# A change to a kernel

A Trainium2 kernel in raw Bass. Each change is traced through the code before it is run; then its result is given, and at the end why.

## The inputs

From the reference program:

~~~python
kernel_name = 'mk_flamingo_gated_d1_seqx_r4_e39b7e'
~~~

The reference program's inputs, by name, type and shape:

~~~text
x: float32 [8, 512, 256]
ctx_1024: float32 [8, 1601, 256]
g_xattn: float32 [1]
g_ffn: float32 [1]
L0_xattn_Wq: float32 [256, 256]
L0_xattn_Wk: float32 [256, 256]
L0_xattn_Wv: float32 [256, 256]
L0_xattn_Wo: float32 [256, 256]
L0_ffn_router_w: float32 [8, 256]
L0_ffn_w1: float32 [8, 256, 1024]
L0_ffn_w2: float32 [8, 1024, 256]
~~~

## The kernel

This version passes the check below. Parts that the changes do not touch are left out, as marked.

~~~python
from contextlib import ExitStack
import numpy as np
import concourse.bass as bass
from concourse import mybir
ALU = mybir.AluOpType
ACT = mybir.ActivationFunctionType
AX = mybir.AxisListType
F32 = mybir.dt.float32
BF16 = mybir.dt.bfloat16
I32 = mybir.dt.int32
U32 = mybir.dt.uint32
SP_ENGINE = mybir.EngineType.SP
DVE_ENGINE = mybir.EngineType.DVE
P = 128
B, N, D = 8, 512, 256
L = 1601
H = 16
DH = D // H
E, HID = 8, 1024
EPS = 1e-5
PLAN_STEPS = 17
KC = D // P
NT = N // P
LT = (L + P - 1) // P
GH = 4
G = H // GH
STEPS = G * LT
UNITS = 2 * STEPS
RING = 4
SLOTS = 3
K_PART = (0, 0, 0, 1, 1, 1, 2, 2)
Q_PART = (0, 1, 2, 0, 1, 2, 0, 1)
BLOCKS = len(K_PART)
KCHUNK = 4
KCOLS = [(L * i) // KCHUNK for i in range(KCHUNK + 1)]
KCMAX = max(KCOLS[i + 1] - KCOLS[i] for i in range(KCHUNK))
CHUNKS = KC + KC * KCHUNK
VF = (LT + 1) // 2
TOKENS = B * N
ROW = D + 2
BLK = 128
PAD_ROWS = N + BLK
REGION = TOKENS + BLK
SPARE = E * REGION
NBLK = (2 * TOKENS) // BLK + E - 1
HC = HID // P
LOADS = 16 * 2 * BLOCKS
FILL_AT = {
    1: ("next", "k", 0), 3: ("next", "k", 1), 4: ("tail", "o_turn", 3), 5: ("tail", "attn_turn", 1),
    7: ("tail", "out_proj", 0), 9: ("tail", "out_proj", 1), 11: ("next", "k", 2), 13: ("next", "k", 3),
    15: ("next", "k", 4), 16: ("cur", "o_turn", 0), 18: ("next", "k", 5), 19: ("tail", "row_turn", 0),
    20: ("tail", "row_turn", 1), 22: ("tail", "logits", 0), 24: ("next", "k", 6), 26: ("next", "k", 7),
    27: ("next", "x_turn", 0), 28: ("next", "x_turn", 1), 29: ("cur", "o_turn", 1), 31: ("next", "q", 0),
    33: ("next", "q", 1), 35: ("next", "v", 0), 37: ("next", "v", 1), 38: ("tail", "prefix", 0),
    40: ("next", "v", 2), 42: ("next", "v", 3), 44: ("next", "v", 4), 46: ("next", "v", 5),
    47: ("next", "v", 6), 48: ("cur", "attn_turn", 0), 49: ("cur", "o_turn", 2),
}
LAST_BATCH_FILL_AT = {**FILL_AT, 44: ("tail", "pads", 0)}
HALVED = ("k", "q", "v", "own_v", "out_proj")
LAST_V = (("v", VF - 1), ("own_v", VF - 1))
FIRST_BATCH_FILL_AT = {
    1: ("cur", "own_v", 3), 3: ("cur", "own_v", 4), 5: ("cur", "own_v", 5), 6: ("cur", "own_v", 6),
    11: ("next", "k", 0), 13: ("next", "k", 1), 15: ("next", "k", 2), 16: ("cur", "o_turn", 0),
    18: ("next", "k", 3), 20: ("next", "k", 4), 22: ("next", "k", 5), 24: ("next", "k", 6), 26: ("next", "k", 7),
    27: ("next", "x_turn", 0), 28: ("next", "x_turn", 1), 29: ("cur", "o_turn", 1), 31: ("next", "q", 0),
    33: ("next", "q", 1), 35: ("next", "v", 0), 37: ("next", "v", 1), 39: ("next", "v", 2), 41: ("next", "v", 3),
    42: ("cur", "o_turn", 2), 44: ("next", "v", 4), 46: ("next", "v", 5), 47: ("next", "v", 6),
    48: ("cur", "attn_turn", 0),
}
EARLY = (("k", 0), ("k", 1), ("x_turn", 0), ("x_turn", 1), ("k", 2), ("q", 0), ("k", 3), ("k", 4), ("k", 5), ("k", 6),
         ("k", 7), ("q", 1), ("v", 0), ("v", 1), ("v", 2))
EARLY_SPLIT = [piece for piece in EARLY if piece[0] in ("k", "q")]
EARLY_COPIED = [piece for piece in EARLY if piece[0] not in ("k", "q")]
BANKS_EARLY = 8
WARM_TURNS = 24
ORDER = [KC + i for i in range(KC * KCHUNK)] + list(range(KC))
LOGITS = 22
ROUTE = 25
PLACE = 39
OUT = 9
STATS_X = (7, 11, 12, 13)
CENTRE_X = 17
class Iteration:
    def __init__(self, b, tail=True, cur=True, nxt=True):
        self.b, self.tail, self.cur, self.next = b, tail, cur, nxt
        has = {"tail": tail, "cur": cur, "next": nxt}
        self.ahead = nxt and not (b + 2 >= B)
        self.table = FIRST_BATCH_FILL_AT if b == 0 else LAST_BATCH_FILL_AT if b == B - 1 else FILL_AT
        order = [self.table[s] for s in sorted(self.table) if has[self.table[s][0]]]
        self.number = {(name, i): n for n, (_, name, i) in enumerate(order)}
        self.fills = len(order)
        full = len(FILL_AT)
        ahead = sum(1 for kind, _, _ in FILL_AT.values() if kind == "next")
        self.base = 0 if b == 0 else len(FIRST_BATCH_FILL_AT) + (b - 1) * full
    def fill(self, s):
        if s not in self.table:
            return None
        kind, name, i = self.table[s]
        return (name, i) if {"tail": self.tail, "cur": self.cur, "next": self.next}[kind] else None
    def halves(self, s):
        now, after = self.fill(s), self.fill(s + 1)
        begun = after and after[0] in HALVED and after not in LAST_V
        assert not (begun and now) or now[0] in HALVED
        if now:
            split = now[0] in HALVED and now not in LAST_V
            return [(now, (1,) if split else (0, 1))]
        return [(after, (0,))] if begun else []
    def chunk(self, name, i):
        c = i if name == "q" else KC + i
        return c, ORDER.index(c), columns(name, i)
    def made(self, name, i):
        return self.base + self.number[(name, i)] + 1
def columns(name, i):
    return N if name == "q" else KCOLS[i % KCHUNK + 1] - KCOLS[i % KCHUNK]
def over_batches(eng, run):
    run(Iteration(0, tail=False))
    for b in range(1, B - 1):
        run(Iteration(b))
    run(Iteration(B - 1, nxt=False))
def wait(eng, sem, value):
    if not (isinstance(value, int) and value <= 0):
        eng.wait_ge(sem, value)
def wait_apart(eng, sem, value, passed):
    eng.wait_ge(sem, value)
    eng.sem_inc(passed, 1)
class Chain:
    def __init__(self, eng, sem, before):
        self.eng, self.sem, self.n, self.any = eng, sem, before, False
    def __call__(self, ins):
        self.n, self.any = self.n + 1, True
        ins.then_inc(self.sem, 1)
    def settle(self):
        if self.any:
            self.eng.wait_ge(self.sem, self.n)
def in_turn(chain, steps):
    chain.settle()
    next(steps, None)
def rows_of(lt):
    return min(P, L - lt * P)
def attention_and_routing(nc, ctx, block, keep, x, ctx_t, g_xattn, g_ffn, wq_t, wk_t, wv_t, wo_t, router_t,
                          w1, w2, out, routed, q_parts_dram, k_parts_dram):
    ident, tri, ones, pad_row, plan = (keep[name] for name in ("ident", "tri", "ones", "pad_row", "plan"))
    w1_all, w2_all, pads_in, expert_in = (keep[name] for name in ("w1_all", "w2_all", "pads_in", "expert_in"))
    x_rows = x.rearrange("b (t p) c -> b p t c", p=P)
    out_rows = out[0:TOKENS, :].rearrange("(b t p) c -> b p t c", p=P, t=NT)
    ctx_rows = ctx_t.rearrange("b (k p) l -> b p k l", p=P)
    def sb(name, shape, dt=F32):
        return ctx.enter_context(nc.sbuf_tensor(name, shape, dt))
    def sem(name):
        return ctx.enter_context(nc.semaphore(name))
    def under(weights, at, shape, dt=F32):
        n = int(np.prod(shape)) * (2 if dt == BF16 else 4) // 4
        names = " ".join("abcdef"[0:len(shape)])
        flat = weights[:, at:at + n]
        return (flat.bitcast(dt) if dt != F32 else flat).rearrange(
            f"p ({names}) -> p {names}", **{"abcdef"[i]: n for i, n in enumerate(shape)})
# ... lines 157 to 215 left out
    EARLY_PART = 3 * N // 2
    half_tiles = [range(2 * half, 2 * half + 2) for half in range(2)]
    half_cols = [slice(half * N // 2, (half + 1) * N // 2) for half in range(2)]
    scores = ctx.enter_context(nc.psum_tensor("scores", [P, 2 * SLOTS, N], F32))
    acc = ctx.enter_context(nc.psum_tensor("acc", [P, N], F32))
    spare = ctx.enter_context(nc.psum_tensor("spare", [P, N], F32))
    def early_bank(n):
        return (*(scores[:, i, :] for i in range(2 * SLOTS)), spare[:, :], acc[:, :])[n % BANKS_EARLY]
    wq_in, wk_in, wv_in, wo_in = (sem(f"{w}_in") for w in ("wq", "wk", "wv", "wo"))
    gates_in = sem("gates_in")
# ... lines 226 to 264 left out
    place_step = sem("place_step")
    rows_out = sem("rows_out")
    x2_stored = sem("x2_stored")
    centred1 = sem("centred1")
# ... lines 269 to 287 left out
    pads_known = sem("pads_known")
    keep.update(room=room, projections=projections, q_stack=q_stack, parts=parts, row_t=row_t, scores=scores, spare=spare,
                plan_step=plan_step, rows_out=rows_out, x2_stored=x2_stored, last_placed=last_placed)
    passed_sp, passed_dve, passed_pool = (sem(f"passed_{e}") for e in ("sp", "dve", "pool"))
    ROUTE_STEPS, PLACE_STEPS = 25, 6
    DVE_SETUP = 6 + 2 * E
    def load_w1(eng, e):
        eng.dma_start(w1_all[:, e * KC * HID:(e + 1) * KC * HID].rearrange("p (k h) -> p k h", k=KC),
                      w1[e].rearrange("(k p) h -> p k h", p=P)).then_inc(expert_in[e], 16)
    def load_q_block(eng, arrived, b, g, blk):
        eng.dma_start(q_stack[slice(blk, P, BLOCKS), g, :, :],
                      q_parts_dram[b % 2, Q_PART[blk], g * GH * DH:(g + 1) * GH * DH, :].rearrange(
                          "(h c) n -> c h n", c=DH)).then_inc(arrived, 16)
    def load_k_block(eng, arrived, b, g, blk, cols=slice(0, L)):
        eng.dma_start(k_stack[slice(blk, P, BLOCKS), g, :, cols],
                      k_parts_dram[b % 2, K_PART[blk], g * GH * DH:(g + 1) * GH * DH, cols].rearrange(
                          "(h c) n -> c h n", c=DH)).then_inc(arrived, 16)
    def stacks_by(b, g):
        return b * LOADS - (LOADS if b > 0 and g == 0 else 0)
    HALFWAY = KCOLS[KCHUNK // 2]
    def store_early(eng, name, i):
        at = EARLY_SPLIT.index((name, i))
        eng.wait_ge(parts_ready, at + 1)
        if name == "q":
            eng.dma_start(q_parts_dram[0, :, i * P:(i + 1) * P, :].rearrange("s p n -> p s n"),
                          early_parts[:, at, :, :]).then_inc(early_stored[at], 16)
        else:
            m, i = i // KCHUNK, i % KCHUNK
            eng.dma_start(k_parts_dram[0, :, m * P:(m + 1) * P, KCOLS[i]:KCOLS[i + 1]].rearrange("s p n -> p s n"),
                          early_parts[:, at, :, 0:KCOLS[i + 1] - KCOLS[i]]).then_inc(early_stored[at], 16)
    def stored_early(eng, *pieces):
        for piece in pieces:
            eng.wait_ge(early_stored[EARLY_SPLIT.index(piece)], 16)
    @block.sync
    def _(sp):
        def store_parts(it, c):
            b = it.b
            sp.wait_ge(parts_ready, (b + 1) * CHUNKS + ORDER.index(c) + 1)
            if c < KC:
                sp.dma_start(q_parts_dram[(b + 1) % 2, :, c * P:(c + 1) * P, :].rearrange("s p n -> p s n"),
                             parts[:, c % 2, :, :]).then_inc(parts_stored[c % 2], 16)
            else:
                m, i = (c - KC) // KCHUNK, (c - KC) % KCHUNK
                n = KCOLS[i + 1] - KCOLS[i]
                sp.dma_start(k_parts_dram[(b + 1) % 2, :, m * P:(m + 1) * P, KCOLS[i]:KCOLS[i + 1]].rearrange("s p n -> p s n"),
                             parts[:, c % 2, :, 0:n]).then_inc(parts_stored[c % 2], 16)
        def load_stacks(b, g):
            for blk in range(BLOCKS):
                load_q_block(sp, stack_in[g], b, g, blk)
                load_k_block(sp, stack_in[g], b, g, blk)
        def load_x(it):
            sp.wait_ge(fill_taken, it.made("x_turn", 1))
            sp.dma_start(x_in[:, :, :], x_rows[it.b + 2]).then_inc(x_loaded, 16)
        def load_ctx(it):
            sp.wait_ge(fill_taken, it.made("v", VF - 1))
            sp.dma_start(ctx_sb[:, :, :], ctx_rows[it.b + 2]).then_inc(ctx_loaded, 16)
        def first():
            sp.dma_start(x_in[:, :, :], x_rows[0]).then_inc(x_loaded, 16)
            for c in range(KCHUNK):
                cols = slice(KCOLS[c], KCOLS[c + 1])
                sp.dma_start(ctx_sb[:, :, cols], ctx_rows[0][:, :, cols]).then_inc(early_ctx[c], 16)
            for w_sb, w, w_in in ((wv_sb, wv_t, wv_in), (wo_sb, wo_t, wo_in), (router_sb, router_t, wo_in)):
                sp.dma_start(w_sb[:, :, :], w.rearrange("(k p) n -> p k n", p=P)).then_inc(w_in, 16)
            for i in range(3):
                store_early(sp, "k", i)
            stored_early(sp, ("k", 0), ("k", 1))
            for blk in range(BLOCKS):
                load_k_block(sp, early_k_in[0], 0, 0, blk, slice(0, HALFWAY))
            store_early(sp, "k", 3)
            stored_early(sp, ("k", 2), ("k", 3))
            for blk in range(BLOCKS):
                load_k_block(sp, early_k_in[1], 0, 0, blk, slice(HALFWAY, L))
            stored_early(sp, ("q", 0))
            load_stacks(0, 1)
            sp.wait_ge(early_copied, KC)
            sp.dma_start(x_in[:, :, :], x_rows[1]).then_inc(x_loaded, 16)
# ... lines 364 to 389 left out
            if it.ahead:
                load_x(it)
            if it.next:
                stores = CHUNKS // 2 * 16
                store_parts(it, 0)
                wait_apart(sp, parts_stored[0], (b + 1) * stores, passed_sp)
                wait_apart(sp, parts_stored[1], (b + 1) * stores - 16, passed_sp)
                sp.wait_ge(scores_ready, b * UNITS + 2 * LT)
                load_stacks(b + 1, 0)
                store_parts(it, 1)
                wait_apart(sp, parts_stored[1], (b + 1) * stores, passed_sp)
                for g in range(1, G - 1):
                    sp.wait_ge(scores_ready, b * UNITS + (g + 1) * 2 * LT)
                    load_stacks(b + 1, g)
            if it.ahead:
                load_ctx(it)
        def load_w1_behind(group):
            for e in range(E):
                if min(G, -(-(e + 1) * KC * HID // (GH * L // 2))) == group:
                    load_w1(sp, e)
        def write_pads():
            sp.dma_start(routed[SPARE:SPARE + BLK, :], pad_row[:, :]).then_inc(pads_in, 16)
            sp.wait_ge(pads_known, 1)
            for e in range(E):
                at = nc.values_load(plan[0:1, e + 2 * NBLK:e + 2 * NBLK + 1], engines=[SP_ENGINE], min_val=0,
                                    max_val=SPARE - PAD_ROWS)
                sp.dma_start(routed[bass.ds(at, PAD_ROWS), :].rearrange("(k p) c -> p k c", p=P),
                             pad_row[:, :].unsqueeze(1).to_broadcast([P, PAD_ROWS // P, ROW])).then_inc(pads_in, 16)
        def last():
            b = B - 1
            for group in range(1, G + 1):
                sp.wait_ge(scores_ready, b * UNITS + group * 2 * LT)
                load_w1_behind(group)
                if group == G - 1:
                    write_pads()
            sp.wait_ge(vz_ready, B * STEPS)
            sp.wait_ge(pv_done, B * STEPS)
            for e in range(E):
                sp.dma_start(w2_all[:, e * HC * D:(e + 1) * HC * D].rearrange("p (k c) -> p k c", k=HC),
                             w2[e].rearrange("(k p) c -> p k c", p=P)).then_inc(expert_in[e], 16)
            sp.wait_ge(last_x2_ready, NT)
            sp.dma_start(out_rows[b], x2[:, :, :]).then_inc(x2_stored, 16)
        first()
        over_batches(sp, run)
        last()
        sp.wait_ge(x2_stored, B * 16)
    @block.tensor
    def _(pe):
        def turn_x(bank, i):
            for t in range(NT):
                mm = pe.transpose(bank[:, t * P:(t + 1) * P], x_in[:, t, i * P:(i + 1) * P], ident[:, :])
            return mm
        def project_q(bank, i, halves):
            for k in halves:
                mm = pe.matmul(bank[:, :], wq_sb[:, k, i * P:(i + 1) * P], x_t[:, k, :], start=(k == 0), stop=(k == KC - 1))
            return mm
        def project_k(bank, i, halves):
            m, c = i // KCHUNK, i % KCHUNK
            for k in halves:
                mm = pe.matmul(bank[:, 0:KCOLS[c + 1] - KCOLS[c]], wk_sb[:, k, m * P:(m + 1) * P],
                               ctx_sb[:, k, KCOLS[c]:KCOLS[c + 1]], start=(k == 0), stop=(k == KC - 1))
            return mm
        def project_v(bank, i, halves):
            for lt in (2 * i + h for h in halves if 2 * i + h < LT):
                r = rows_of(lt)
                for k in range(KC):
                    mm = pe.matmul(bank[0:r, (lt % 2) * D:(lt % 2 + 1) * D], ctx_sb[:, k, lt * P:lt * P + r],
                                   wv_sb[:, k, :], start=(k == 0), stop=(k == KC - 1))
            return mm
        def first():
            pe.wait_ge(constants, 1)
            for _ in range(WARM_TURNS):
                pe.transpose(acc[:, 0:P], ones[:, :], ident[:, :])
            for n, (name, i) in enumerate(EARLY):
                if n >= BANKS_EARLY:
                    before = EARLY[n - BANKS_EARLY]
                    if before in EARLY_SPLIT:
                        pe.wait_ge(early_split, EARLY_SPLIT.index(before) + 1)
                    else:
                        pe.wait_ge(early_copied, EARLY_COPIED.index(before) + 1)
                if (name, i) == ("k", 0):
                    pe.wait_ge(wk_in, 16)
                if name == "k" and i < KCHUNK:
                    pe.wait_ge(early_ctx[i], 16)
                if (name, i) == ("x_turn", 0):
                    pe.wait_ge(constants, 1)
                    pe.wait_ge(xn_ready, 2)
                if (name, i) == ("q", 0):
                    pe.wait_ge(wq_in, 16)
                    pe.wait_ge(early_copied, KC)
                if (name, i) == ("v", 0):
                    pe.wait_ge(wv_in, 16)
                bank = early_bank(n)
                if name == "k":
                    mm = project_k(bank, i, (0, 1))
                elif name == "q":
                    mm = project_q(bank, i, (0, 1))
                elif name == "v":
                    mm = project_v(bank, i, (0, 1))
                else:
                    mm = turn_x(bank, i)
                mm.then_inc(early_ready, 1)
        def fill(it, name, i, halves):
            b = it.b
            if 0 not in halves:
                pass
            elif name != "logits":
                wait(pe, fill_taken, it.made(name, i) - 1)
            if name == "x_turn":
                pe.wait_ge(xn_ready, 2 * (b + 2))
                mm = turn_x(spare, i)
            elif name == "q":
                mm = project_q(spare, i, halves)
            elif name == "k":
                if i == 0 and 0 in halves:
                    pe.wait_ge(ctx_loaded, (b + 1) * 16)
                mm = project_k(spare, i, halves)
            elif name in ("v", "own_v"):
                if (name, i) == ("own_v", len(EARLY_COPIED) - KC) and 0 in halves:
                    pe.wait_ge(early_copied, len(EARLY_COPIED))
                mm = project_v(spare, i, halves)
            elif name == "o_turn":
                pe.wait_ge(acc_taken, b * G + i + 1 if i < G - 1 else b * G)
                for t in range(NT):
                    mm = pe.transpose(spare[:, t * P:(t + 1) * P], o_acc[:, t * P:(t + 1) * P], ident[:, :])
            elif name == "attn_turn":
                for t in range(NT):
                    mm = pe.transpose(spare[:, t * P:(t + 1) * P], attn[:, t, i * P:(i + 1) * P], ident[:, :])
            elif name == "out_proj":
                if i == 0:
                    pe.wait_ge(wo_in, 32)
                for t in (2 * i + h for h in halves):
                    for k in range(KC):
                        mm = pe.matmul(spare[:, (t % 2) * D:(t % 2 + 1) * D], attn_t[:, k, t * P:(t + 1) * P],
                                       wo_sb[:, k, :], start=(k == 0), stop=(k == KC - 1))
            elif name == "row_turn":
                pe.wait_ge(rows_ready, 2 * b)
                for t in range(NT):
                    mm = pe.transpose(spare[:, t * P:(t + 1) * P], routed_rows[:, 0, t, i * P:(i + 1) * P], ident[:, :])
            elif name == "logits":
                for t in range(NT // 2, NT):
                    for k in range(KC):
                        mm = pe.matmul(spare[:, t * E:(t + 1) * E], row_t[:, k, t * P:(t + 1) * P],
                                       router_sb[:, k, :], start=(k == 0), stop=(k == KC - 1))
            elif name == "pads":
                mm = pe.matmul(spare[:, 0:E], ones[:, :], seen[:, :], start=True, stop=True)
            else:
                pe.wait_ge(route_step, b * ROUTE_STEPS)
                pe.matmul(spare[:, 0:NT * E], tri[:, :], chosen[:, :, :], start=True, stop=False)
                mm = pe.matmul(spare[:, 0:NT * E], ones[:, :], seen_at[:, :, :], start=False, stop=True)
            if 1 in halves:
                mm.then_inc(fill_ready, 1)
        def first_logits(it):
            pe.wait_ge(fill_taken, it.made("logits", 0) - 1)
            for t in range(NT // 2):
                for k in range(KC):
                    pe.matmul(spare[:, t * E:(t + 1) * E], row_t[:, k, t * P:(t + 1) * P],
                              router_sb[:, k, :], start=(k == 0), stop=(k == KC - 1))
        def unit_scores(b, s, p):
# ... lines 549 to 553 left out
                    pe.wait_ge(early_q_in, 16 * BLOCKS)
                    pe.wait_ge(early_k_in[0], 16 * BLOCKS)
            if b == 0 and g == 0 and p == 0 and lt == HALFWAY // P:
                pe.wait_ge(early_k_in[1], 16 * BLOCKS)
            wait(pe, exp_done, b * UNITS + (u - SLOTS + 1 if u >= SLOTS else (-1, 0, -2)[u]))
            if b == 0 and u < SLOTS:
                held = EARLY[u * 2 + 1 + BANKS_EARLY]
                if held in EARLY_SPLIT:
                    pe.wait_ge(early_split, EARLY_SPLIT.index(held) + 1)
                else:
                    pe.wait_ge(early_copied, EARLY_COPIED.index(held) + 1)
            for j in (2 * p, 2 * p + 1):
                r = rows_of(lt)
                mm = pe.matmul(scores[0:r, 2 * (u % SLOTS) + j % 2, :], k_stack[:, g, j, lt * P:lt * P + r],
                               q_stack[:, g, j, :], start=True, stop=True)
            mm.then_inc(scores_ready, 1)
        def weigh(b, s):
            lt = s % LT
            r = rows_of(lt)
            pe.wait_ge(vz_ready, b * STEPS + s + 1)
            if lt == 0:
                wait(pe, acc_taken, b * G + s // LT)
            for j in range(GH):
                mm = pe.matmul(acc[32 * j:32 * j + 32, :], vz[0:r, s % RING, j, :], probs[0:r, s % RING, j, :],
                               start=(lt == 0), stop=(lt == LT - 1))
            mm.then_inc(pv_done, 1)
        def run(it):
            for s in range(STEPS):
                if it.cur:
                    unit_scores(it.b, s, 0)
                for f, halves in it.halves(s):
                    fill(it, *f, halves)
                if it.tail and s == LOGITS - 1:
                    first_logits(it)
                if it.cur:
                    unit_scores(it.b, s, 1)
                if s >= 2 and it.cur:
                    weigh(it.b, s - 2)
                if s < 2 and it.tail:
                    weigh(it.b - 1, STEPS + s - 2)
        def last():
            b = B - 1
            fills = Iteration(b, nxt=False)
            def project(t, k):
                return pe.matmul(scores[:, 2 + (t + 2) % NT, 0:D], attn_t[:, k, t * P:(t + 1) * P], wo_sb[:, k, :],
                                 start=(k == 0), stop=(k == KC - 1))
            weigh(b, STEPS - 2)
            pe.wait_ge(fill_taken, fills.base + fills.fills)
            pe.wait_ge(exp_done, B * UNITS - 2)
            for t in half_tiles[0]:
                project(t, 0)
            weigh(b, STEPS - 1)
            pe.wait_ge(exp_done, B * UNITS)
            for t in half_tiles[1]:
                project(t, 0)
            for half in range(2):
                pe.wait_ge(acc_taken, B * G + half)
                for t in half_tiles[half]:
                    mm = pe.transpose(scores[:, half, t * P:(t + 1) * P], o_acc[:, t * P:(t + 1) * P], ident[:, :])
                mm.then_inc(last_o_turned, 1)
            for half in range(2):
                pe.wait_ge(last_attn_ready, half + 1)
                for t in half_tiles[half]:
                    mm = pe.transpose(scores[:, half, t * P:(t + 1) * P], attn[:, t, P:2 * P], ident[:, :])
                mm.then_inc(last_attn_turned, 1)
            for half in range(2):
                pe.wait_ge(last_attn_copied, half + 1)
                for t in half_tiles[half]:
                    project(t, 1).then_inc(last_projected, 1)
            for half in range(2):
                pe.wait_ge(rows_ready, 2 * b + half + 1)
                for k in range(KC):
                    for t in half_tiles[half]:
                        mm = pe.transpose(scores[:, 2 * half + k, t * P:(t + 1) * P], routed_rows[:, 0, t, k * P:(k + 1) * P], ident[:, :])
                    mm.then_inc(last_rows_turned, 1)
                pe.wait_ge(last_row_t_by_act, 2 + half)
                if half == 1:
                    pe.wait_ge(last_row_t_by_dve, 1)
                for t in half_tiles[half]:
                    for k in range(KC):
                        mm = pe.matmul(spare[:, t * E:(t + 1) * E], row_t[:, k, t * P:(t + 1) * P],
                                       router_sb[:, k, :], start=(k == 0), stop=(k == KC - 1))
            mm.then_inc(last_logits_ready, 1)
            pe.wait_ge(last_chosen, 1)
            pe.matmul(spare[:, 0:NT * E], tri[:, :], chosen[:, :, :], start=True, stop=False)
            pe.matmul(spare[:, 0:NT * E], ones[:, :], seen[:, :].unsqueeze(1).to_broadcast([P, NT, E]), start=False, stop=False)
            for t in range(NT - 1):
                mm = pe.matmul(spare[:, (t + 1) * E:NT * E], ones[:, :],
                               chosen[:, t, :].unsqueeze(1).to_broadcast([P, NT - 1 - t, E]), start=False, stop=(t == NT - 2))
            mm.then_inc(last_prefixed, 1)
            pe.matmul(acc[:, 0:E], ones[:, :], seen[:, :], start=True, stop=False)
            for t in range(NT):
                mm = pe.matmul(acc[:, 0:E], ones[:, :], chosen[:, t, :], start=False, stop=(t == NT - 1))
            mm.then_inc(counted, 1)
        first()
        over_batches(pe, run)
        last()
    @block.scalar
    def _(act):
        def first():
            act.dma_start(wk_sb[:, :, :], wk_t.rearrange("(k p) n -> p k n", p=P)).then_inc(wk_in, 16)
            act.dma_start(wq_sb[:, :, :], wq_t.rearrange("(k p) n -> p k n", p=P)).then_inc(wq_in, 16)
            for g_sb, g_in in ((gx, g_xattn), (gf, g_ffn)):
                act.dma_start(g_sb[:, :], g_in.partition_broadcast(P)).then_inc(gates_in, 16)
            act.wait_ge(dve_setup, DVE_SETUP)
            act.wait_ge(gates_in, 32)
            act.activation(tgx[:, :], gx[:, :], ACT.Tanh).then_inc(tanh_ready, 1)
            act.activation(tgf[:, :], gf[:, :], ACT.Tanh).then_inc(tanh_ready, 1)
            for n, (name, i) in enumerate(EARLY):
                act.wait_ge(early_ready, n + 1)
                bank = early_bank(n)
                if name in ("q", "k"):
                    cols = columns(name, i)
                    act.activation(early_parts[:, EARLY_SPLIT.index((name, i)), 0, 0:cols], bank[:, 0:cols], ACT.Copy,
                                   scale=D ** -0.5 if name == "q" else 1.0).then_inc(high_ready, 1)
                elif name == "x_turn":
                    act.copy(x_t[:, i, :], bank[:, :]).then_inc(early_copied, 1)
                else:
                    act.copy(v_ones[:, 0, 2 * i:2 * i + 2, :, 0:DH],
                             bank[:, :].rearrange("p (t h c) -> p t h c", t=2, h=H)).then_inc(early_copied, 1)
        def take(it, name, i):
            b = it.b
            if name in ("q", "k"):
                c, at, n = it.chunk(name, i)
                act.wait_ge(fill_ready, it.made(name, i))
                wait(act, parts_stored[c % 2], (b * (CHUNKS // 2) + at // 2) * 16)
                act.activation(parts[:, c % 2, 0, 0:n], spare[:, 0:n], ACT.Copy,
                               scale=D ** -0.5 if name == "q" else 1.0).then_inc(high_ready, 1)
            elif name in ("v", "own_v"):
                act.wait_ge(fill_ready, it.made(name, i))
                if (name, i) == ("v", 0) and b > 0:
                    act.wait_ge(vz_ready, b * STEPS)
                m = min(2, LT - 2 * i)
                r = rows_of(2 * i) if m == 1 else P
                act.copy(v_ones[0:r, (b + 1 if name == "v" else b) % 2, 2 * i:2 * i + m, :, 0:DH],
                         spare[0:r, 0:m * D].rearrange("p (t h c) -> p t h c", t=m, h=H)).then_inc(fill_taken, 1)
            elif name == "x_turn":
                act.wait_ge(fill_ready, it.made(name, i))
                act.copy(x_t[:, i, :], spare[:, :]).then_inc(fill_taken, 1)
            elif name == "logits":
                act.wait_ge(fill_taken, it.made("logits", 0))
                act.activation(prob[:, 1, :, :], prob[:, 0, :, :], ACT.Exp).then_inc(route_exp, 1)
        def last():
            for half in range(2):
                act.wait_ge(last_attn_turned, half + 1)
                act.copy(attn_t[:, 1, half_cols[half]], scores[:, half, half_cols[half]]).then_inc(last_attn_copied, 1)
            for half, k in ((0, 0), (0, 1), (1, 0)):
                act.wait_ge(last_rows_turned, 2 * half + k + 1)
                act.copy(row_t[:, k, half_cols[half]], scores[:, 2 * half + k, half_cols[half]]).then_inc(last_row_t_by_act, 1)
            act.wait_ge(last_logits_shifted, 1)
            act.activation(prob[:, 1, :, :], prob[:, 0, :, :], ACT.Exp).then_inc(route_exp, 1)
        def run(it):
            b = it.b
            for s in range(STEPS):
                if b == 0 and s < RING:
                    for at in range(CHUNKS):
                        if s * GH * N < (at + 1) * EARLY_PART and at * EARLY_PART < (s + 1) * GH * N:
                            act.wait_ge(early_stored[at], 16)
                if s < STEPS - 1 and it.fill(s) and it.fill(s)[0] != "logits":
                    take(it, *it.fill(s))
                if s == LOGITS + 1 and it.tail:
                    take(it, "logits", 0)
                if not it.cur:
                    continue
                for p in range(2):
# ... lines 719 to 724 left out
                    for j in (2 * p, 2 * p + 1):
                        e = act.activation(probs[0:r, s % RING, j, :], scores[0:r, 2 * (u % SLOTS) + j % 2, :],
                                           ACT.Exp, bias=negmax[0:r, u % 4, j % 2:j % 2 + 1],
                                           accum_out=z[0:r, s % RING, j:j + 1])
# ... lines 729 to 735 left out
    def _(dve):
# ... lines 737 to 743 left out
        def bc(ap):
            return ap.unsqueeze(2).to_broadcast([P, NT, E])
        def pick(chain, k, values, free):
            chain(dve.tensor_reduce(top[:, k, :], values, AX.X, ALU.max))
            yield
            chain(dve.tensor_tensor(tmp[:, 0, :, :], values, bc(top[:, k, :]), ALU.is_equal))
            yield
            chain(dve.tensor_tensor(tmp[:, 0, :, :], tmp[:, 0, :, :],
                                    first_of[:, :].unsqueeze(1).to_broadcast([P, NT, E]), ALU.mult))
            yield
            chain(dve.tensor_reduce(top[:, free, :], tmp[:, 0, :, :], AX.X, ALU.max))
            yield
            chain(dve.tensor_tensor(one_hot[:, k, :, :], tmp[:, 0, :, :], bc(top[:, free, :]), ALU.is_equal))
            yield
        def first():
            dve.wait_ge(x_loaded, 16)
            for t in range(NT):
                dve.bn_stats(stats1[:, t, :], x_in[:, t, :]).then_inc(stats_done, 1)
            dve.wait_ge(stats_done, NT)
            for t in range(NT):
                dve.bn_aggr(mv1[:, t, :], stats1[:, t, :]).then_inc(mv_ready, 1)
            dve.wait_ge(rstd_step, 2)
            for t in range(NT):
                row = dve.tensor_scalar(x_in[:, t, :], x_in[:, t, :], mv1[:, t, 0:1], rstd1[:, 1, t:t + 1],
                                        ALU.subtract, ALU.mult)
                if t % 2:
                    row.then_inc(xn_ready, 1)
            for at, (name, i) in enumerate(EARLY_SPLIT):
                n = EARLY.index((name, i))
                cols = columns(name, i)
                high, middle, low = (early_parts[:, at, part, 0:cols] for part in range(3))
                dve.wait_ge(high_ready, at + 1)
                dve.scalar_tensor_tensor(out=resid[:, at % 2, 0:cols], in0=early_bank(n)[:, 0:cols],
                                         scalar=D ** -0.5 if name == "q" else 1.0, in1=high,
                                         op0=ALU.mult, op1=ALU.subtract).then_inc(early_split, 1)
                dve.wait_ge(early_split, at + 1)
                dve.tensor_copy(middle, resid[:, at % 2, 0:cols]).then_inc(middle_ready, 1)
                dve.wait_ge(middle_ready, at + 1)
                dve.tensor_tensor(low, resid[:, at % 2, 0:cols], middle, ALU.subtract).then_inc(parts_ready, 1)
# ... lines 783 to 868 left out
        def reciprocals(b, s):
            r = rows_of(s % LT)
            dve.wait_ge(exp_done, b * UNITS + 2 * s + 2)
            dve.reciprocal(rz[0:r, s % RING, :], z[0:r, s % RING, :]).then_inc(rz_ready, 1)
        def take_acc(b, g):
            dve.wait_ge(pv_done, b * STEPS + (g + 1) * LT)
            dve.tensor_copy(o_acc[:, :], acc[:, :]).then_inc(acc_taken, 1)
        def run(it):
            b = it.b
            for s in range(STEPS):
                for p in range(2):
                    if it.cur:
                        u = 2 * s + p
                        r = rows_of(s % LT)
                        dve.wait_ge(scores_ready, b * UNITS + u + 1)
                        dve.tensor_reduce(negmax[0:r, u % 4, :], scores[0:r, 2 * (u % SLOTS):2 * (u % SLOTS) + 2, :],
                                          AX.X, ALU.max, negate=True).then_inc(negmax_ready, 1)
                    if p == 1 and s == 1 and it.tail:
# ... lines 887 to 927 left out
        def last():
# ... lines 929 to 931 left out
            for cols in half_cols:
                dve.tensor_copy(o_acc[:, cols], acc[:, cols]).then_inc(acc_taken, 1)
            for half in range(2):
                turned_o = scores[:, half, :].rearrange("p (t j c) -> p t j c", t=NT, j=GH)
                tiles = slice(2 * half, 2 * half + 2)
                dve.wait_ge(last_o_turned, half + 1)
# ... lines 938 to 943 left out
            for half in range(2):
                for t in half_tiles[half]:
                    dve.wait_ge(last_projected, t + 1)
                    dve.scalar_tensor_tensor(out=x2[:, t, :], in0=scores[:, 2 + (t + 2) % NT, 0:D], scalar=tgx[:, 0:1],
                                             in1=x2[:, t, :], op0=ALU.mult, op1=ALU.add).then_inc(last_x2_ready, 1)
                for t in half_tiles[half]:
                    dve.wait_ge(last_x2_ready, t + 1)
                    dve.bn_stats(stats2[:, t, :], x2[:, t, :]).then_inc(stats2_done, 1)
                for t in half_tiles[half]:
                    dve.wait_ge(stats2_done, b * NT + t + 1)
                    dve.bn_aggr(mv2[:, t, :], stats2[:, t, :]).then_inc(mv2_ready, 1)
            dve.wait_ge(rows_out, b * 2 * NT * 16 + 16)
            for half in range(2):
                dve.wait_ge(rstd2_step, 2 * (b + half + 1))
# ... lines 958 to 961 left out
            dve.wait_ge(last_rows_turned, 4)
            dve.tensor_copy(row_t[:, 1, half_cols[1]], scores[:, 3, half_cols[1]]).then_inc(last_row_t_by_dve, 1)
            logits = spare[:, 0:NT * E].rearrange("p (t e) -> p t e", t=NT)
            dve.wait_ge(last_logits_ready, 1)
# ... lines 966 to 969 left out
            def chain(ins):
                routing(ins)
                routing.settle()
# ... lines 973 to 999 left out
        def chain(ins):
            steps(ins)
            steps.settle()
        dve.wait_ge(counted, 1)
        chain(dve.tensor_copy(count[:, :], acc[:, 0:E]))
        chain(dve.tensor_scalar(count_up[:, :], count[:, :], float(BLK - 1), None, ALU.add))
        chain(dve.tensor_scalar(blocks_i[:, :], count_up[:, :], BLK.bit_length() - 1, None, ALU.logical_shift_right))
# ... lines 1007 to 1024 left out
    def _(pool):
        pool.memset(ident[:, :], 0.0).then_inc(keep["built"], 1)
        pool.memset(tri[:, :], 1.0).then_inc(keep["built"], 1)
        pool.memset(ones[:, :], 1.0).then_inc(keep["built"], 1)
        pool.memset(pad_row[:, 0:D + 1], 0.0).then_inc(keep["built"], 1)
        pool.iota(token[:, :], pattern=[[P, NT]], base=0, channel_multiplier=1,
# ... lines 1031 to 1035 left out
        pool.wait_ge(keep["built"], 7)
        pool.affine_select(out=ident[:, :], in_=ident[:, :], compare_op=ALU.not_equal, fill=1.0, base=0,
                           pattern=[[-1, P]], channel_multiplier=1).then_inc(keep["built"], 1)
        pool.affine_select(out=tri[:, :], in_=tri[:, :], compare_op=ALU.is_gt, fill=0.0, base=0,
# ... lines 1040 to 1043 left out
        def one_over_deviation(mv, rstd, step, before):
            pool.tensor_scalar(rstd[:, 0, :], mv[:, :, 1], EPS, None, ALU.add).then_inc(step, 1)
            pool.wait_ge(step, before + 1)
            pool.tensor_tensor(rstd[:, 1, :], rstd[:, 0, :], minus_half[:, :], ALU.pow).then_inc(step, 1)
            pool.wait_ge(step, before + 2)
        def by_row(op, out, in0, factor, half):
            t = slice(2 * half, 2 * half + 2)
            return pool.tensor_tensor(out[:, t, 0:D], in0[:, t, 0:D], factor[:, t].unsqueeze(2).to_broadcast([P, 2, D]), op)
        def first():
            pool.wait_ge(mv_ready, NT)
            one_over_deviation(mv1, rstd1, rstd_step, 0)
            store_early(pool, "q", 0)
            stored_early(pool, ("q", 0))
            for blk in range(BLOCKS):
                load_q_block(pool, early_q_in, 0, 0, blk)
            for i in range(KCHUNK, 2 * KCHUNK):
                store_early(pool, "k", i)
            store_early(pool, "q", 1)
            pool.dma_start(out[TOKENS:TOKENS + P, :], pad_row[:, 0:D]).then_inc(rows_out, 16)
            pool.wait_ge(early_copied, len(EARLY_COPIED))
        def weigh_values(b, s):
            g, lt = s // LT, s % LT
            r = rows_of(lt)
            pool.wait_ge(rz_ready, b * STEPS + s + 1)
            wait(pool, pv_done, b * STEPS + s - RING + 1)
            pool.tensor_tensor(vz[0:r, s % RING, :, 0:DH + 1], v_ones[0:r, b % 2, lt, g * GH:(g + 1) * GH, :],
                               rz[0:r, s % RING, :].unsqueeze(2).to_broadcast([r, GH, DH + 1]),
                               ALU.mult).then_inc(vz_ready, 1)
        def run(it):
            b = it.b
            for s in range(STEPS):
# ... lines 1075 to 1082 left out
                if it.tail and s == OUT + 4:
                    wait_apart(pool, mv2_ready, b * NT, passed_pool)
                    one_over_deviation(mv2, rstd2, rstd2_step, (b - 1) * 2)
                    pool.wait_ge(rows_out, (b - 1) * 2 * NT * 16 + 16)
                if it.tail and s in (OUT + 4, OUT + 5):
                    by_row(ALU.subtract, routed_rows[:, 1, :, :], x2, mv2[:, :, 0], s - OUT - 4).then_inc(centred2, 1)
# ... lines 1089 to 1116 left out
                if it.tail and STEPS - 2 * NT <= s:
# ... lines 1118 to 1121 left out
                    pool.indirect_dma_start(
                        out=routed, out_offset=bass.IndirectOffsetOnAxis(place[:, k, t:t + 1], 0),
                        in_=routed_rows[:, k, t, :], in_offset=None).then_inc(rows_out, 16)
        def last():
            b = B - 1
            weigh_values(b, STEPS - 1)
            for half in range(2):
                tiles = slice(2 * half, 2 * half + 2)
                pool.wait_ge(mv2_ready, b * NT + 2 * (half + 1))
                pool.tensor_scalar(rstd2[:, 0, tiles], mv2[:, tiles, 1], EPS, None, ALU.add).then_inc(rstd2_step, 1)
                pool.wait_ge(rstd2_step, 2 * (b + half) + 1)
                pool.tensor_tensor(rstd2[:, 1, tiles], rstd2[:, 0, tiles], minus_half[:, tiles], ALU.pow).then_inc(rstd2_step, 1)
            for half in range(2):
                tiles = slice(2 * half, 2 * half + 2)
                pool.wait_ge(rows_ready, 2 * b + half + 1)
                pool.tensor_copy(routed_rows[:, 1, tiles, 0:D], routed_rows[:, 0, tiles, 0:D]).then_inc(rows1_ready, 1)
            pool.wait_ge(rows1_ready, 2 * B)
            pool.wait_ge(pads_in, (E + 1) * 16)
            pool.wait_ge(last_placed, 1)
            for k in range(2):
                for t in range(NT):
                    pool.indirect_dma_start(
                        out=routed, out_offset=bass.IndirectOffsetOnAxis(place[:, k, t:t + 1], 0),
                        in_=routed_rows[:, k, t, :], in_offset=None).then_inc(rows_out, 16)
        first()
        over_batches(pool, run)
        last()
def experts(nc, ctx, block, keep, routed, out):
    ident, plan, w1_all, w2_all = (keep[name] for name in ("ident", "plan", "w1_all", "w2_all"))
    pads_in, expert_in = keep["pads_in"], keep["expert_in"]
    MIDDLE = NBLK - 5
    BANKS = HC * BLK // 512
    HB = HC // BANKS
    assert MIDDLE % 2 == 0 and BLK == P
    def sb(name, shape, dt=F32):
        return ctx.enter_context(nc.sbuf_tensor(name, shape, dt))
    def sem(name):
        return ctx.enter_context(nc.semaphore(name))
# ... lines 1160 to 1165 left out
    ps_rows = keep["spare"]
    ps_hidden = keep["scores"][:, 0:2 * BANKS, :]
    ps_y = keep["scores"][:, 2 * BANKS:2 * BANKS + 2, :]
    rows_in = [sem(f"rows_in_{slot}") for slot in range(2)]
    experts_here = sem("experts_here")
    w1_ready = sem("w1_ready")
    w2_ready = sem("w2_ready")
    turned = sem("turned")
    rows_taken = sem("rows_taken")
    gates_taken = sem("gates_taken")
    hidden_ready = sem("hidden_ready")
    gelu_done = sem("gelu_done")
    y_ready = sem("y_ready")
    scaled = sem("scaled")
    added = sem("added")
    passed_pool, passed_dve = (sem(f"passed_in_experts_{e}") for e in ("pool", "dve"))
    def over_blocks(eng, run):
        run(1, 1, False)
        run(2, 0, False)
        with eng.Fori(0, MIDDLE // 2) as i:
            run(i * 2 + 3, 1, False)
            run(i * 2 + 4, 0, False)
        run(NBLK - 2, (NBLK - 2) % 2, False)
        run(NBLK - 1, (NBLK - 1) % 2, True)
    @block.sync
    def _(sp):
        sp.wait_ge(pads_in, (E + 1) * 16)
        sp.wait_ge(keep["plan_step"], PLAN_STEPS)
        sp.wait_ge(keep["rows_out"], B * 2 * NT * 16 + 16)
        def load(j, slot):
            at = nc.values_load(plan[0:1, bass.ds(j + NBLK, 1)], engines=[SP_ENGINE], min_val=0, max_val=SPARE)
            wait(sp, rows_taken, j - 1)
            wait(sp, gates_taken, j - 1)
            sp.dma_start(rows[:, slot, :], routed[bass.ds(at, BLK), :]).then_inc(rows_in[slot], 16)
        load(0, 0)
        load(1, 1)
        with sp.Fori(0, (NBLK - 3) // 2) as i:
            load(i * 2 + 2, 0)
            load(i * 2 + 3, 1)
        load(NBLK - 1, (NBLK - 1) % 2)
    @block.tensor
    def _(pe):
        def turn(j, slot):
            pe.wait_ge(rows_in[slot], (j // 2 + 1) * 16)
            wait(pe, rows_taken, j)
            for k in range(KC):
                mm = pe.transpose(ps_rows[:, k * BLK:(k + 1) * BLK], rows[:, slot, k * P:(k + 1) * P], ident[:, :])
            mm.then_inc(turned, 1)
        def first(j, slot):
            pe.wait_ge(rows_taken, j + 1)
            pe.wait_ge(w1_ready, j + 1)
            wait(pe, gelu_done, (j - 1) * BANKS)
            for h in range(HC):
                for k in range(KC):
                    mm = pe.matmul(ps_hidden[:, slot * BANKS + h // HB, (h % HB) * BLK:(h % HB + 1) * BLK],
                                   w1_sb[:, slot, k * HID + h * P:k * HID + (h + 1) * P],
                                   rows_t[:, slot, k * BLK:(k + 1) * BLK], start=(k == 0), stop=(k == KC - 1))
                if h % HB == HB - 1:
                    mm.then_inc(hidden_ready, 1)
        def second(j, slot):
            pe.wait_ge(w2_ready, j + 1)
            wait(pe, scaled, j - 1)
            for h in range(HC):
                if h % HB == 0:
                    pe.wait_ge(gelu_done, j * BANKS + h // HB + 1)
                mm = pe.matmul(ps_y[:, slot, 0:D], hidden[:, slot, h * BLK:(h + 1) * BLK],
                               w2_sb[:, slot, h * D:(h + 1) * D], start=(h == 0), stop=(h == HC - 1))
            mm.then_inc(y_ready, 1)
        def run(j, slot, last):
            first(j, slot)
            if not last:
                turn(j + 1, 1 - slot)
            second(j - 1, 1 - slot)
        pe.wait_ge(keep["last_placed"], 1)
        turn(0, 0)
        first(0, 0)
        turn(1, 1)
        over_blocks(pe, run)
        second(NBLK - 1, (NBLK - 1) % 2)
    @block.scalar
    def _(act):
        def run(j, slot, last):
            for q in range(BANKS):
                act.wait_ge(hidden_ready, j * BANKS + q + 1)
                if q == 0:
                    wait(act, y_ready, j - 1)
                act.activation(hidden[:, slot, q * 512:(q + 1) * 512], ps_hidden[:, slot * BANKS + q, :],
                               ACT.Gelu).then_inc(gelu_done, 1)
        run(0, 0, False)
        over_blocks(act, run)
    @block.vector
    def _(dve):
        def expert(j):
            e = nc.values_load(plan[0:1, bass.ds(j, 1)], engines=[DVE_ENGINE], min_val=0, max_val=E - 1)
            wait_apart(dve, experts_here, e + 1, passed_dve)
            return e
        def take_w1(j, slot, e):
            wait(dve, hidden_ready, (j - 1) * BANKS)
            dve.tensor_copy(w1_sb[:, slot, :], w1_all[:, bass.ds(e * (KC * HID), KC * HID)]).then_inc(w1_ready, 1)
        def take_w2(j, slot, e):
            wait(dve, y_ready, j - 1)
            dve.tensor_copy(w2_sb[:, slot, :], w2_all[:, bass.ds(e * (HC * D), HC * D)]).then_inc(w2_ready, 1)
        def take_rows(j, slot):
            dve.wait_ge(turned, j + 1)
            dve.tensor_copy(rows_t[:, slot, :], ps_rows[:, 0:KC * BLK]).then_inc(rows_taken, 1)
        def take_gates(j, slot):
            wait(dve, added, (j - 1) * 16)
            dve.wait_ge(rows_in[slot], (j // 2 + 1) * 16)
            dve.tensor_copy(gate_token[:, slot, :], rows[:, slot, D:ROW]).then_inc(gates_taken, 1)
        def scale(j, slot):
            dve.wait_ge(y_ready, j + 1)
            dve.wait_ge(gates_taken, j + 1)
            wait(dve, added, (j - 1) * 16)
            dve.tensor_scalar(result[:, slot, :], ps_y[:, slot, 0:D], gate_token[:, slot, 0:1], None,
                              ALU.mult).then_inc(scaled, 1)
        def run(j, slot, last):
            if not last:
                e = expert(j + 1)
                take_w1(j + 1, 1 - slot, e)
            take_gates(j, slot)
            if not last:
                take_rows(j + 1, 1 - slot)
            scale(j - 1, 1 - slot)
            if not last:
                take_w2(j + 1, 1 - slot, e)
        e = expert(0)
        take_w1(0, 0, e)
        take_rows(0, 0)
        take_w2(0, 0, e)
        take_gates(0, 0)
        e = expert(1)
        take_w1(1, 1, e)
        take_rows(1, 1)
        take_w2(1, 1, e)
        over_blocks(dve, run)
        scale(NBLK - 1, (NBLK - 1) % 2)
    @block.gpsimd
    def _(pool):
        for e in range(E):
            pool.wait_ge(expert_in[e], 32)
            pool.sem_inc(experts_here, 1)
        pool.wait_ge(keep["x2_stored"], B * 16)
        pool.wait_ge(keep["rows_out"], B * 2 * NT * 16 + 16)
        def add(j, slot):
            pool.wait_ge(scaled, j + 1)
            if not isinstance(j, int) or j > 0:
                wait_apart(pool, added, j * 16, passed_pool)
            pool.indirect_dma_start(
                out=out, out_offset=bass.IndirectOffsetOnAxis(gate_token[:, slot, 1:2].bitcast(U32), 0),
                in_=result[:, slot, :], in_offset=None, compute_op=ALU.add).then_inc(added, 16)
# ... lines 1316 to 1318 left out
def flamingo_block(nc, x, ctx_t, g_xattn, g_ffn, wq_t, wk_t, wv_t, wo_t, router_t, w1, w2, out):
    routed = nc.dram_tensor("routed", (SPARE + BLK, ROW), F32, kind="Internal").ap()
    q_parts_dram = nc.dram_tensor("q_parts", (2, 3, D, N), BF16, kind="Internal").ap()
    k_parts_dram = nc.dram_tensor("k_parts", (2, 3, D, L), BF16, kind="Internal").ap()
    with ExitStack() as ctx:
        keep = {name: ctx.enter_context(nc.sbuf_tensor(name, [P, n], dt))
                for name, n, dt in (("ident", P, F32), ("tri", P, F32), ("ones", P, F32), ("pad_row", ROW, F32),
                                    ("plan", 3 * NBLK, I32), ("w1_all", E * KC * HID, F32),
                                    ("w2_all", E * HC * D, F32))}
        for name in ("built", "pads_in"):
            keep[name] = ctx.enter_context(nc.semaphore(name))
        keep["expert_in"] = [ctx.enter_context(nc.semaphore(f"expert_in_{e}")) for e in range(E)]
# ... lines 1331 to 1334 left out
def kernel(**inputs):
# ... lines 1336 to 1338 left out
    def turned(a):
        return np.ascontiguousarray(np.swapaxes(np.asarray(a), -1, -2))
# ... lines 1341 to 1355 left out
    args = [nc.dram_tensor(f"in_{name}", a.shape, mybir.dt.from_np(a.dtype), kind="ExternalInput").ap()
            for name, a in given]
    out = nc.dram_tensor("out", (TOKENS + P, D), F32, kind="ExternalOutput").ap()
# ... lines 1359 to 1362 left out
~~~

## The check

Each version is built for the chip and then run in the instruction-level simulator with its race detector on. The run must end, and the outputs must be finite and agree with the reference within bounds. A version can fail by a data race, a semaphore race, a deadlock, NaN or inf, wrong values, a read of memory that it has not written, or a refusal by the build. The simulator fills memory that was never written with NaN and refuses most reads of bytes that still belong to an earlier tile.

## Change 1, to the kernel above

~~~diff
--- before.py
+++ after.py
@@ -73,6 +73,7 @@
 EARLY_COPIED = [piece for piece in EARLY if piece[0] not in ("k", "q")]
 BANKS_EARLY = 8
 WARM_TURNS = 24
+WARM_PROJECTED, WARM_ROUTING, WARM_ROWS = 12, 20, 20
 ORDER = [KC + i for i in range(KC * KCHUNK)] + list(range(KC))
 LOGITS = 22
 ROUTE = 25
@@ -456,10 +457,12 @@
                     mm = pe.matmul(bank[0:r, (lt % 2) * D:(lt % 2 + 1) * D], ctx_sb[:, k, lt * P:lt * P + r],
                                    wv_sb[:, k, :], start=(k == 0), stop=(k == KC - 1))
             return mm
+        def keep_warm(bank, turns):
+            for _ in range(turns):
+                pe.transpose(bank[:, 0:P], ones[:, :], ident[:, :])
         def first():
             pe.wait_ge(constants, 1)
-            for _ in range(WARM_TURNS):
-                pe.transpose(acc[:, 0:P], ones[:, :], ident[:, :])
+            keep_warm(acc, WARM_TURNS)
             for n, (name, i) in enumerate(EARLY):
                 if n >= BANKS_EARLY:
                     before = EARLY[n - BANKS_EARLY]
@@ -620,6 +623,7 @@
                 pe.wait_ge(last_attn_copied, half + 1)
                 for t in half_tiles[half]:
                     project(t, 1).then_inc(last_projected, 1)
+            keep_warm(scores[:, 0, :], WARM_PROJECTED)
             for half in range(2):
                 pe.wait_ge(rows_ready, 2 * b + half + 1)
                 for k in range(KC):
@@ -634,6 +638,7 @@
                         mm = pe.matmul(spare[:, t * E:(t + 1) * E], row_t[:, k, t * P:(t + 1) * P],
                                        router_sb[:, k, :], start=(k == 0), stop=(k == KC - 1))
             mm.then_inc(last_logits_ready, 1)
+            keep_warm(acc, WARM_ROUTING)
             pe.wait_ge(last_chosen, 1)
             pe.matmul(spare[:, 0:NT * E], tri[:, :], chosen[:, :, :], start=True, stop=False)
             pe.matmul(spare[:, 0:NT * E], ones[:, :], seen[:, :].unsqueeze(1).to_broadcast([P, NT, E]), start=False, stop=False)
@@ -645,6 +650,8 @@
             for t in range(NT):
                 mm = pe.matmul(acc[:, 0:E], ones[:, :], chosen[:, t, :], start=False, stop=(t == NT - 1))
             mm.then_inc(counted, 1)
+            pe.wait_ge(rows_out, (2 * NT * B - 1) * 16 + 16)
+            keep_warm(scores[:, 5, :], WARM_ROWS)
         first()
         over_batches(pe, run)
         last()
~~~

### Trace

1. Hunks in order.
- `WARM_PROJECTED, WARM_ROUTING, WARM_ROWS = 12, 20, 20`: three constants.
- `keep_warm(bank, turns)`: PE transposes of `ones` into `bank[:, 0:P]`, no semaphore. `first` uses it on `acc`, 24 turns.
- `last`, after the projections: 12 turns into `scores[:, 0, 0:128]`.
- `last`, after `last_logits_ready`: 20 turns into `acc[:, 0:128]`.
- `last`, after `counted`: a PE wait on `rows_out`, then 20 turns into `scores[:, 5, 0:128]`.

2. Helper and `first`. `keep_warm(acc, WARM_TURNS)` expands to `pe.transpose(acc[:, 0:P], ones[:, :], ident[:, :])` 24 times, as before. Operands are fp32 [128,128] in SBUF and the output is 512 bytes per partition in one PSUM bank, legal for TensorE. `ones` and `ident` come from Pool, covered by `pe.wait_ge(constants, 1)`; the printed lines change neither later. No new allocation occurs.

3. Bank 0 after the projections: can ACT or DVE still read it? Attention transposes put half 0 in `scores[:, 0, 0:256]`. ACT copies it with `.then_inc(last_attn_copied, 1)`. PE waits for 1, then 2, before the warm turns. The earlier DVE reading of `turned_o` precedes `last_attn_ready`, with its body left out, but bank 0 was already rewritten by the attention transposes after that wait. Scores readers are covered by `pe.wait_ge(exp_done, B * UNITS)`. The projections for t=0,1,2,3 use banks 4, 5, 2, 3, so the DVE accumulation reads miss bank 0. Closed on the reader side.

4. Bank 0 on the writer side: could a warm turn overwrite a row transpose? The first real write, half 0, k=0, t=0, comes later on PE. The Trainium skill's TensorE page says matmuls start and complete in program order. ACT reads bank 0 only after `last_rows_turned` reaches 1, attached to a later transpose. The final data is the row transpose.

5. `acc` during routing: the last readers of attention sums are `dve.tensor_copy(o_acc[:, cols], acc[:, cols])`. Before them `acc_taken` is B*G-1 = 31, so the two copies make 32 and 33. PE waits for 32 at half 0 and 33 at half 1 long before the warm turns. The count matmul begins `pe.matmul(acc[:, 0:E], ..., start=True, stop=False)`, so warm values are overwritten, and DVE reads count only at `counted` 1. `spare`, holding the logits DVE is reading, is another bank.

6. Bank 5 after counting: t=1 projection used 2+(1+2)%4 = 5. DVE's read produces `last_x2_ready`, then statistics, and the routing chain ends in `last_chosen`, on which PE has waited. Parts of that chain are left out, but DVE issues the bank-5 read and waits for `last_x2_ready` t+1 before statistics in printed code. Later, experts use BANKS = 8*128/512 = 2, so `ps_y` is banks 4 and 5. Its slot 1 is bank 5; `second` writes it with `start=(h == 0)` after the warm turns on the same PE queue. DVE's `scale` waits for `y_ready`. No stale value reaches it.

7. Can the added wait deadlock? `rows_out` gets 16 from the pad store in Pool `first`, and 2*NT = 8 indirect DMAs per batch over 8 batches: 16 + 64*16 = 1040. The wait value is (64-1)*16+16 = 1024, below the total. The final Pool scatters wait for `last_placed`, whose predecessor `last_prefixed` was incremented before the wait. PE holds nothing they need. It is reachable.

8. Who makes 1024? Before the last batch the value is 16+56*16 = 912. Pool's `last` then issues eight `indirect_dma_start` with `.then_inc(rows_out, 16)` and no wait between them. The wait needs 112 more, seven DMAs' worth, while eight, totalling 128, are in flight. Does the queue fix which seven? The Trainium skill's DMA page says each DMA spreads over engines that finish independently, and that two in-flight DMAs on one semaphore can fill each other's count. So the eighth DMA's increments can help reach 1024 while an earlier one is unfinished: different increments can meet this wait.

9. Do the other `rows_out` waits have this shape? DVE waits for `b * 2 * NT * 16 + 16` = 912 at b=7, and Pool for (b-1)*128+16; the experts wait for 1040. These are full batch totals. 1024 alone falls inside an unordered group. `added` is waited in full before each next DMA, and `expert_in` is per expert. No printed line orders the eight scatters.

10. Weighing. Bank uses close by `last_attn_copied`, `acc_taken`, and PE order; values stay right, since nothing consumes the warm results. The fault is the wait at 1024, present on every schedule as an ambiguous wait, though harmless to data. The forecast is that the race detector reports a semaphore race on `rows_out`. The remaining doubt is whether it treats one Pool queue's completions as ordered.

Verdict before the run: it fails with a semaphore race (chance of passing: 24 in 100).

### Result

The version failed with a semaphore race.

~~~text
SemaphoreRace: PE (I-6935) waits for semaphore $172 rows_out >= 1024, which can be met by Pool (I-16154) (incremented it to 928), Pool (I-16157) (incremented it to 944), Pool (I-16160) (incremented it to 960), Pool (I-16163) (incremented it to 976), Pool (I-16166) (incremented it to 992), Pool (I-16169) (incremented it to 1008), Pool (I-16172) (incremented it to 1024) and also by Pool (I-16157) (incremented it to 944), Pool (I-16160) (incremented it to 960), Pool (I-16163) (incremented it to 976), Pool (I-16166) (incremented it to 992), Pool (I-16169) (incremented it to 1008), Pool (I-16172) (incremented it to 1024), Pool (I-16175) (incremented it to 1040): on hardware the wait may pass after either.
~~~

## Trying a fix

Step 8 found this fault: PE's wait on `rows_out` >= 1024 falls among the last batch's unordered scatters, so increments 928–1024 or 944–1040 can meet it. It needs the full total, 1040, after which nothing increments; step 9 clears the other printed waits.

~~~diff
--- before.py
+++ after.py
@@ -651,5 +651,5 @@
                 mm = pe.matmul(acc[:, 0:E], ones[:, :], chosen[:, t, :], start=False, stop=(t == NT - 1))
             mm.then_inc(counted, 1)
-            pe.wait_ge(rows_out, (2 * NT * B - 1) * 16 + 16)
+            pe.wait_ge(rows_out, B * 2 * NT * 16 + 16)
             keep_warm(scores[:, 5, :], WARM_ROWS)
         first()
~~~

At 1040 the pad store and all 64 scatters are counted and no increment remains outside the wait. Pool's scatters depend on `last_placed`, which needs `last_prefixed`, already issued before this wait, so no cycle forms. The three warm bursts write banks whose readers have been waited for. The remaining risk is an ordering fault at one of those banks, hidden so far by the semaphore race. Chance of passing: 93 in 100.

The patched version passed the check.

The pass confirms that a wait at 1040 removes the semaphore race, and no fault showed behind it (not run on a chip). The patch cures the fault. The line that increments `last_placed` is left out, so the absence of a cycle rests on the pass. "It needs the full total" is too strong: the total before the last batch, 912, at which DVE waits, is determined too, though PE would then not wait for any of the last eight scatters. Given up is only the overlap of the last warm turns with the final scatter's completion; the loader of rows waits for 1040 anyway. A separate semaphore for the eighth scatter could keep the earlier start, but the experts' two waits for 1040 would then have to become 1024 and a wait on the new semaphore (not run).

## Why change 1 failed

The deciding rule is that, where a wait counts the increments of DMAs in flight, an uncounted increment is safe only if it is ordered after the wait or after the increments that the wait counted. The Trainium skill's DMA page gives the reason: engines finish independently. Before the change, the printed waits on `rows_out` stood at whole batch totals.

By the code, an early pass on a chip would only move the warm transposes in time, leaving the data unharmed (not run on a chip).

The trace in hindsight. The forecast was right, and step 8 decided it; its count holds.

The result settles the doubt left in step 10 for this wait: the checker does not treat the increments of one Pool queue's scatters on `rows_out` as ordered. Step 6 leaned partly on the left-out routing chain up to `last_chosen`. Step 7's total is the value at which the patched version waits, and its pass bears out that this total is reached.

To carry over. When a wait is added on a semaphore shared by several DMAs in flight, list which of them can make up the threshold. A value short of their full total is ambiguous unless each increment left out is ordered after the wait or after the increments that it counted. Issue from one queue does not give that order, and the rule holds even if the work behind the wait is only warm-up.
